# A change to a kernel

A Trainium2 kernel in raw Bass. Each change is traced through the code before it is run; then its result is given, and at the end why.

## The inputs

From the reference program:

~~~python
kernel_name = 'mk_gnn_resnorm_d2_gnn_r8_234b8b'
~~~

The reference program's inputs, by name, type and shape:

~~~text
x: float32 [6250, 128]
src: int32 [206250]
dst: int32 [206250]
edge_attr_128: float32 [206250, 128]
L0_gnn_eps: float32 []
L0_gnn_We: float32 [128, 128]
L0_gnn_be: float32 [128]
L0_gnn_W1: float32 [128, 128]
L0_gnn_b1: float32 [128]
L0_gnn_bn_g: float32 [128]
L0_gnn_bn_b: float32 [128]
L0_gnn_bn_rm: float32 [128]
L0_gnn_bn_rv: float32 [128]
L0_gnn_W2: float32 [128, 128]
L0_gnn_b2: float32 [128]
L0_gnn_ln_g: float32 [128]
L0_gnn_ln_b: float32 [128]
L1_gnn_W: float32 [128, 128]
L1_gnn_W_self: float32 [128, 128]
~~~

## The kernel

This version passes the check below. Parts that the changes do not touch are left out, as marked.

~~~python
import numpy as np
import concourse.bass as bass
from concourse import mybir
F32 = mybir.dt.float32
BF16 = mybir.dt.bfloat16
F16 = mybir.dt.float16
I32 = mybir.dt.int32
ALU = mybir.AluOpType
ACT = mybir.ActivationFunctionType
AX = mybir.AxisListType.X
P = 128
D = 128
J = 8
H = 2
JH = J // H
GE = P * J
W = 40
WW = 512
NT = 125
TC = 5
CN = NT * TC
QN = 8
QT = 4
QG = 4
HN = 50
CB = HN * QN
GW = QG * QN
DG = 10
HP = 10
NP_ = HN // HP
ROUND = 12582912.0
EPS = 1e-5
CH = (19, 8)
SQ = ((4, 15), (4,))
RT = ((6, 17), (6,))
def program(nc, x, src, dst, ea, eps, We, be, W1, b1, bn_g, bn_b, bn_rm, bn_rv, W2, b2, ln_g, ln_b,
            Wm, Wself, out):
    N = x.shape[0]
    E = src.shape[0]
    G = -(-E // GE)
    PAIRS = G // 2
    assert G == 2 * PAIRS and N % (2 * CN) == 0
    DUP = G * GE - E
    CPAIRS = N // (2 * CN)
    NW = -(-N // WW)
    NPAD = NW * WW
    assert NPAD >= N + W
    KT = E // P
    KREM = E - KT * P
    KC = -(-(KT + 1) // P)
    KPAD = KC * P
    KFULL = KT // P
    NQ = QG * G
    DC = 10
    assert HN * NT == N and DC * CN == N and DC * 2 * DG * GW >= N and NQ * QN >= N and KREM > 0
    x2_dram = nc.dram_tensor("x2_rows", (N, D), F32, kind="Internal").ap()
    counts = nc.dram_tensor("counts", (G, P, HN * GW), F16, kind="Internal").ap()
    from contextlib import ExitStack
    ctx = ExitStack()
    with ctx:
        def sb(name, shape, dt=F32):
            return ctx.enter_context(nc.sbuf_tensor(name, shape, dt))
        def ps(name, shape):
            return ctx.enter_context(nc.psum_tensor(name, shape, F32))
        def sem(name):
            return ctx.enter_context(nc.semaphore(name))
        acc = sb("acc", [P, NPAD])
        iota = sb("iota", [P, NPAD])
# ... lines 69 to 85 left out
        be3 = sb("be3", [3, D], BF16)
        ones3 = sb("ones3", [3, P], BF16)
        reg = sb("reg", [P, 5760])
        Rh = [reg[:, n * 800:(n + 1) * 800].bitcast(BF16).rearrange("p (t c) -> p t c", t=QT) for n in range(2)]
        cbuf = [reg[:, 1600 + b * 800:2400 + b * 800].bitcast(F16).rearrange("p (t n) -> p t n", t=HN)
                for b in range(2)]
        Lh = [reg[:, 3200 + n * 256:3456 + n * 256].bitcast(BF16).rearrange("p (t c) -> p t c", t=QT)
              for n in range(2)]
        ea_sb = [reg[:, 3712 + b * 1024:4736 + b * 1024].rearrange("p (j d) -> p j d", j=J) for b in range(2)]
        z = reg[0:NT, 0:2560].rearrange("p (s t d) -> p s t d", s=4, t=TC)
        rest = reg[0:NT, 2560:3840].rearrange("p (s t d) -> p s t d", s=2, t=TC)
        hT = reg[:, 3840:4465].rearrange("p (t n) -> p t n", t=TC)
        aT = reg[:, 4480:5105].rearrange("p (t n) -> p t n", t=TC)
        srci = [sb(f"srci{b}", [P, J], I32) for b in range(2)]
        dsti = [sb(f"dsti{b}", [P, J], I32) for b in range(2)]
        xg = [sb(f"xg{b}", [P, J, D]) for b in range(2)]
        mix = sb("mix", [P, 9600])
        parts = mix[0:NT, :].bitcast(BF16).rearrange("p (s t d) -> p s t d", s=3, t=HN)
        lo_all = mix[:, 0:KPAD]
        kk_all = mix[:, KPAD:2 * KPAD]
        bq_all = mix[:, 2 * KPAD:3 * KPAD]
        at = 3 * KPAD
        eaT = [mix[:, at + h * 512:at + h * 512 + 512].rearrange("p (j e) -> p j e", j=JH) for h in range(H)]
        at += 1024
        pre = [mix[:, at + h * 512:at + h * 512 + 512].rearrange("p (j e) -> p j e", j=JH) for h in range(H)]
        at += 1024
        msg = [mix[:, at + h * 512:at + h * 512 + 512].rearrange("p (j e) -> p j e", j=JH) for h in range(H)]
        assert at + 1024 <= 9600
        big = sb("big", [P, 12800])
        drow = big[:, 0:KPAD]
        srow = big[:, KPAD:2 * KPAD]
        drow_i, srow_i = drow.bitcast(I32), srow.bitcast(I32)
        drow_f = big[:, 2 * KPAD:3 * KPAD]
        srow_f = big[:, 3 * KPAD:4 * KPAD]
        iota8 = big[:, 4 * KPAD:4 * KPAD + NQ]
        below = big[:, 4 * KPAD + NQ:4 * KPAD + NQ + KC * NQ // 2].bitcast(BF16).rearrange("p (c q) -> p c q", c=KC)
        assert 4 * KPAD + NQ + KC * NQ // 2 <= 12800
        piece = [big[:, k * 1600:(k + 1) * 1600].bitcast(F16).rearrange("p (g t n) -> p g t n", g=DG, t=HP)
                 for k in range(NP_)]
        whot = big[:, 0:J * WW].rearrange("p (j w) -> p j w", j=J)
        ones_col = sb("ones_col", [P, 1], BF16)
        starts = sb("starts", [1, NQ], I32)
        starts_f = sb("starts_f", [1, NQ])
        tab = sb("tab", [P, CB], F16)
        tab0 = sb("tab0", [P, P], F16)
        key = [sb(f"key{n}", [P, 2, QT]) for n in range(2)]
        found = sb("found", [P, QT])
        fcol = sb("fcol", [P, 2])
        rel = sb("rel", [P, J])
        relm = sb("relm", [P, 2, J])
# ... lines 136 to 150 left out
        psC2 = ps("psC", [P, 8, D])
        psN = psC2
        psC = [psC2[:, 4 * n:4 * n + 4, :].rearrange("p a b -> p (a b)")[:, 0:CB] for n in range(2)]
        psS = [psM2[0:1, 4 * n:4 * n + 4, :].rearrange("p a b -> p (a b)")[:, 0:NQ // 2] for n in range(2)]
        s_const = sem("s_const")
        s_ioc = sem("s_ioc")
# ... lines 157 to 170 left out
        s_rel = sem("s_rel")
        s_hot = sem("s_hot")
        s_seg = sem("s_seg")
        s_acc = sem("s_acc")
# ... lines 175 to 194 left out
        e_nm = sem("e_nm")
        e_bl = sem("e_bl")
        e_cnt = sem("e_cnt")
        e_st = sem("e_st")
        c_key = sem("c_key")
        c_hot = sem("c_hot")
        c_mm = sem("c_mm")
# ... lines 202 to 219 left out
        s_through = sem("s_through")
        s_acc0 = sem("s_acc0")
# ... lines 222 to 227 left out
        block = ctx.enter_context(nc.Block())
        def later(value):
            return not isinstance(value, int) or value > 0
        def edges(t, off):
            return t[bass.ds(off, GE)].rearrange("(p j) -> p j", j=J)
        def attrs(off):
            return ea[bass.ds(off, GE), :].rearrange("(p j) d -> p (j d)", j=J)
        def group_offset(i, b, last):
            return E - GE if last and b == 1 else i * (2 * GE) + b * GE
        def node_rows(t, c):
            return t[bass.ds(c * CN, CN), :].rearrange("(t p) d -> p t d", p=NT)
        SMALL = 3 + 2 + 6 + 3 + 1
        @block.sync
        def _(sp):
            sp.wait_ge(e_clr, 2)
            cut = KFULL * P * P
            for rows_i, t in ((drow_i, dst), (srow_i, src)):
                sp.dma_start(rows_i[:, 0:KFULL * P].rearrange("p (c e) -> p c e", c=KFULL),
                             t[0:cut].rearrange("(c p e) -> p c e", p=P, e=P)).then_inc(e_row, 16)
                sp.dma_start(rows_i[0:KT - KFULL * P, KFULL * P:KPAD],
                             t[cut:KT * P].rearrange("(p e) -> p e", e=P)).then_inc(e_row, 16)
                sp.dma_start(rows_i[KT - KFULL * P:KT - KFULL * P + 1, KFULL * P:KFULL * P + KREM],
                             t[KT * P:E].rearrange("(o e) -> o e", o=1)).then_inc(e_row, 16)
            for k, w in enumerate((We, W1, W2)):
                sp.dma_start(wrow[:, k, :], w).then_inc(s_const, 16)
            sp.dma_start(Wm_sb[:, :], Wm).then_inc(s_const, 16)
            sp.dma_start(Ws_sb[:, :], Wself).then_inc(s_const, 16)
            for k, v in enumerate((b1, bn_g, bn_b, bn_rm, bn_rv)):
                sp.dma_start(cols[:, k:k + 1], v.rearrange("(p o) -> p o", o=1)).then_inc(s_const, 16)
            sp.dma_start(cols[:, 5:6], eps.rearrange("(a o) -> a o", o=1).broadcast_to([P, 1])).then_inc(s_const, 16)
            for k, v in enumerate((b2, ln_g, ln_b)):
                sp.dma_start(rows[:, k, :], v.rearrange("(o d) -> o d", o=1).broadcast_to([P, D])).then_inc(s_const, 16)
            sp.dma_start(be_row[:, 0, :], be.rearrange("(o d) -> o d", o=1)).then_inc(s_const, 16)
            sp.wait_ge(s_prep, 5)
            for k in range(3):
                sp.dma_start(be3[k:k + 1, :], be_part[0:1, k, :]).then_inc(s_be, 16)
            def load(i, b, last):
                off = group_offset(i, b, last)
                if later(16 * J * i):
                    sp.wait_ge(s_xg[b], 16 * J * i)
                sp.sem_inc(s_through, 1)
                if later(2 * i + b - 1):
                    sp.wait_ge(s_acc, 2 * i + b - 1)
                sp.dma_start(srci[b][:, :], edges(src, off)).then_inc(s_ix[b], 16)
                sp.dma_start(dsti[b][:, :], edges(dst, off)).then_inc(s_ea[b], 16)
                if later(H * i):
                    sp.wait_ge(s_tr[b], H * i)
                sp.dma_start(ea_sb[b][:, :, :].rearrange("p j d -> p (j d)"), attrs(off)).then_inc(s_ea[b], 16)
# ... lines 276 to 282 left out
            def general_loads(l, sp_off, g):
                if later(g * NW):
                    sp.wait_ge(g_acc[l], g * NW)
                sp.dma_start(srci[0][:, :], edges(src, sp_off)).then_inc(g_in[l], 16)
                sp.dma_start(dsti[0][:, :], edges(dst, sp_off)).then_inc(g_in[l], 16)
                if l == 0:
                    sp.dma_start(ea_sb[0][:, :, :].rearrange("p j d -> p (j d)"), attrs(sp_off)).then_inc(g_in[l], 16)
            def general(l):
                sp.wait_ge((s_flag, s_flag2)[l], 1)
                v = sp.value_load((flag, flag2)[l][0:1, 0:1], min_val=0, max_val=1)
                with sp.If(v == 1):
                    general_loads(l, 0, 0)
                    with sp.Fori(1, G - 1) as g:
                        general_loads(l, g * GE, g)
                    general_loads(l, E - GE, G - 1)
# ... lines 298 to 300 left out
                def step(i):
                    for b in range(2):
                        c = i * 2 + b
                        if later(16 * i):
                            sp.wait_ge(n_out[l][b], 16 * i)
                        sp.dma_start(xc[b][:, :, :], node_rows(source, c)).then_inc(n_x[l][b], 16)
                    for b in range(2):
                        c = i * 2 + b
                        sp.wait_ge(n_ch[l], c * CH[l] + CH[l])
                        sp.dma_start(node_rows(target, c), oc[b][:, :, :]).then_inc(n_out[l][b], 16)
# ... lines 311 to 318 left out
            def dense_loads(c):
                for h in range(2):
                    for k in range(NP_):
                        if later(c * (2 * NP_) + (h * NP_ + k - NP_ + 1)):
                            sp.wait_ge(p_us, c * (2 * NP_) + (h * NP_ + k - NP_ + 1))
                        sp.dma_start(piece[k][:, :, :, :],
                                     counts[bass.ds(c * (2 * DG) + h * DG, DG), :, k * HP * GW:(k + 1) * HP * GW]
                                     .rearrange("g p (t n) -> p g t n", t=HP)).then_inc(p_ld[k], 16)
# ... lines 327 to 333 left out
        def _(pool):
# ... lines 335 to 337 left out
            pool.memset(ones_col[:, :], 1.0).then_inc(s_ioc, 1)
            pool.wait_ge(s_ioc, 4)
            pool.affine_select(out=ident[:, :], in_=ident[:, :], compare_op=ALU.not_equal, fill=1.0, base=0,
                               pattern=[[-1, P]], channel_multiplier=1).then_inc(s_ioc, 1)
            pool.affine_select(out=keep[:, :], in_=keep[:, :], compare_op=ALU.is_ge, fill=0.0, base=-DUP,
                               pattern=[[1, J]], channel_multiplier=J).then_inc(s_ioc, 1)
            pool.iota(iota[:, :], [[1, NPAD]], base=0, channel_multiplier=0,
                      allow_small_or_imprecise_dtypes=True).then_inc(s_ioc, 1)
            pool.iota(iota8, [[QN, NQ]], base=0, channel_multiplier=0,
                      allow_small_or_imprecise_dtypes=True).then_inc(s_ioc, 1)
            pool.iota(tab[:, :], [[1, CB]], base=1, channel_multiplier=0,
                      allow_small_or_imprecise_dtypes=True).then_inc(s_ioc, 1)
            pool.iota(tab0[:, :], [[1, P]], base=0, channel_multiplier=0,
                      allow_small_or_imprecise_dtypes=True).then_inc(s_ioc, 1)
            def gather(table, idx, rows_, signal):
                pool.sem_inc(s_through, 1)
                for j in range(J):
                    pool.indirect_dma_start(rows_[:, j, :], None, table,
                                            bass.IndirectOffsetOnAxis(ap=idx[:, j:j + 1], axis=0)).then_inc(signal, 16)
            def group(i, b):
                pool.wait_ge(s_ix[b], 16 * i + 16)
                if later(H * i):
                    pool.wait_ge(s_pre[b], H * i)
                gather(x[:, :], srci[b], xg[b], s_xg[b])
# ... lines 362 to 366 left out
            def general(l, table):
                pool.wait_ge((s_flag, s_flag2)[l], 1)
                v = pool.value_load((flag, flag2)[l][0:1, 0:1], min_val=0, max_val=1)
                with pool.If(v == 1):
                    def group(g):
                        pool.wait_ge(g_in[l], g * (48 - 16 * l) + (48 - 16 * l))
                        if later(g * NW):
                            pool.wait_ge(g_acc[l], g * NW)
                        gather(table, srci[0], xg[0], g_xg[l])
                    group(0)
                    with pool.Fori(1, G) as g:
                        group(g)
# ... lines 379 to 402 left out
        def _(act):
            act.wait_ge(s_prep, 7)
            nc.scalar.activation(bn_t[:, 1:2], bn_t[:, 0:1], ACT.Sqrt).then_inc(s_bn, 1)
            for n_, (out_, ps_) in enumerate(((srow[:, 0:J * P], psT2[:, :, :]),
                                              (srow[:, J * P:KPAD], psC2[:, 0:KC - J, :]),
                                              (drow[:, 0:J * P], psM2[:, :, :]),
                                              (drow[:, J * P:KPAD], psT2[:, 0:KC - J, :]))):
                act.wait_ge(e_tr, n_ + 1)
                nc.scalar.copy(out_.rearrange("p (c e) -> p c e", e=P), ps_).then_inc(e_cp, 1)
            def group(i, b):
                g = i * 2 + b
                for h in range(H):
                    act.wait_ge(s_tr[b], H * i + h + 1)
                    if later(4 * i + 2 * b):
                        act.wait_ge(s_mm, 4 * i + 2 * b)
                    nc.scalar.copy(eaT[h][:, :, :], psT[h][:, :, :]).then_inc(s_eaT, 1)
                if later(16 * i):
                    act.wait_ge(c_st[b], 16 * i)
                for q in range(QG):
                    act.wait_ge(c_mm, g * QG + (q + 1))
                    nc.scalar.copy(cbuf[b][:, :, q * QN:(q + 1) * QN],
                                   psC[q % 2].rearrange("p (t n) -> p t n", t=HN)).then_inc(c_ev, 1)
                for h in range(H):
                    act.wait_ge(s_pre[b], H * i + h + 1)
                    if later(2 * i + b):
                        act.wait_ge(s_seg, 2 * i + b)
                    nc.scalar.activation(msg[h][:, :, :], pre[h][:, :, :], ACT.Relu).then_inc(s_msg, 1)
                act.wait_ge(c_ev, g * QG + QG)
                act.dma_start(counts[bass.ds(g, 1), :, :].rearrange("g p f -> (g p) f"),
                              cbuf[b][:, :, :].rearrange("p t n -> p (t n)")).then_inc(c_st[b], 16)
# ... lines 433 to 440 left out
                def general_group(g):
                    for h in range(H):
                        act.wait_ge(g_tr, g * H + (h + 1))
                        if later(g * H):
                            act.wait_ge(g_mm, g * H)
                        nc.scalar.copy(eaT[h][:, :, :], psT[h][:, :, :]).then_inc(g_eaT, 1)
                    for h in range(H):
                        act.wait_ge(g_pre, g * H + (h + 1))
                        if later(g * NW):
                            act.wait_ge(g_seg[0], g * NW)
                        nc.scalar.activation(msg[h][:, :, :], pre[h][:, :, :], ACT.Relu).then_inc(g_msg, 1)
# ... lines 452 to 454 left out
            def step(c):
                act.wait_ge(n_h1, c + 1)
                if later(c):
                    act.wait_ge(n_h2[0], c)
                nc.scalar.activation(aT[:, :, :], psT_node, ACT.Relu, bias=bn_bias[:, :],
                                     scale=bn_scale[:, :]).then_inc(n_a1, 1)
                for k in range(2):
                    act.wait_ge(n_ch[0], c * CH[0] + SQ[0][k])
                    nc.scalar.activation(z[:, 1, :, :], z[:, 0, :, :], ACT.Square).then_inc(n_sq[0], 1)
                    act.wait_ge(n_ch[0], c * CH[0] + RT[0][k])
                    nc.scalar.activation(st[:, 4, :], st[:, 3, :], ACT.Sqrt).then_inc(n_sq[0], 1)
# ... lines 466 to 468 left out
            def dense(c):
                for h in range(2):
                    act.wait_ge(p_us, c * (2 * NP_) + NP_ * (h + 1))
                    nc.scalar.copy(acc[:, bass.ds(c * (2 * DG * GW) + h * DG * GW, DG * GW)],
                                   psA[h][:, 0:DG * GW]).then_inc(p_ev, 1)
# ... lines 474 to 476 left out
            def step(c):
                act.wait_ge(n_xT[1], c + 1)
                if later(c):
                    act.wait_ge(n_h2[1], c)
                nc.scalar.copy(aT[:, :, :], psN_node).then_inc(n_aT, 1)
                act.wait_ge(n_ch[1], c * CH[1] + SQ[1][0])
                nc.scalar.activation(z[:, 1, :, :], z[:, 0, :, :], ACT.Square).then_inc(n_sq[1], 1)
                act.wait_ge(n_ch[1], c * CH[1] + RT[1][0])
                nc.scalar.activation(st[:, 4, :], st[:, 3, :], ACT.Sqrt).then_inc(n_sq[1], 1)
# ... lines 486 to 489 left out
        def _(dve):
            nc.vector.memset(drow_i, -1).then_inc(e_clr, 1)
            nc.vector.memset(srow_i, -1).then_inc(e_clr, 1)
            nc.vector.memset(acc[:, :], 0.0).then_inc(s_acc0, 1)
            nc.vector.memset(found[:, :], 0.0).then_inc(s_acc0, 1)
            nc.vector.memset(vmax[:, :], 0.0).then_inc(s_acc0, 1)
            nc.vector.memset(vmin[:, :], 0.0).then_inc(s_acc0, 1)
            dve.wait_ge(s_const, 16 * SMALL)
            n = [0]
            def prep(ins):
                n[0] += 1
                ins.then_inc(s_prep, 1)
                dve.wait_ge(s_prep, n[0])
# ... lines 503 to 513 left out
            prep(nc.vector.scalar_tensor_tensor(out=bn_bias[:, :], in0=bn_t[:, 3:4], scalar=bn_scale[:, :],
                                                in1=cols[:, 2:3], op0=ALU.mult, op1=ALU.add))
            dve.wait_ge(s_ioc, 10)
            prep(nc.vector.tensor_scalar(keep1[:, :], keep[:, :], -1.0, None, ALU.add))
            dve.wait_ge(s_wT, 1)
            for k, t in enumerate((WeT, W1T, W2T)):
                nc.vector.tensor_copy(t[:, :], psT[0][:, k, :]).then_inc(s_ready, 1)
            dve.wait_ge(s_acc0, 4)
            dve.wait_ge(e_row, 96)
            nc.vector.tensor_copy(srow_f, srow_i).then_inc(e_f, 1)
            nc.vector.tensor_copy(drow_f, drow_i).then_inc(e_f, 1)
            dve.wait_ge(e_f, 2)
            dve.wait_ge(s_ioc, 10)
            for c in range(KC):
                nc.vector.tensor_scalar(below[:, c, :], iota8, drow_f[:, c * P:c * P + 1], None,
                                        ALU.is_gt).then_inc(e_bl, 1)
            m = [0]
            def number(ins):
                m[0] += 1
                ins.then_inc(e_nm, 1)
                dve.wait_ge(e_nm, m[0])
            dve.wait_ge(e_cp, 2)
            number(nc.vector.tensor_scalar(lo_all, srow, 1.0 / NT, 0.5 / NT - 0.5, ALU.mult, ALU.add))
            number(nc.vector.tensor_scalar(kk_all, lo_all, ROUND, None, ALU.add))
            number(nc.vector.tensor_scalar(kk_all, kk_all, -ROUND, None, ALU.add))
            number(nc.vector.scalar_tensor_tensor(out=lo_all, in0=kk_all, scalar=-float(NT), in1=srow,
                                                  op0=ALU.mult, op1=ALU.add))
            dve.wait_ge(e_cp, 4)
            number(nc.vector.tensor_scalar(srow, drow, 1.0 / QN, 0.5 / QN - 0.5, ALU.mult, ALU.add))
            number(nc.vector.tensor_scalar(srow, srow, ROUND, None, ALU.add))
            number(nc.vector.tensor_scalar(bq_all, srow, -ROUND, None, ALU.add))
            number(nc.vector.scalar_tensor_tensor(out=drow, in0=bq_all, scalar=-float(QN), in1=drow,
                                                  op0=ALU.mult, op1=ALU.add))
            number(nc.vector.scalar_tensor_tensor(out=kk_all, in0=kk_all, scalar=float(QN), in1=drow,
                                                  op0=ALU.mult, op1=ALU.add))
            number(nc.vector.tensor_scalar(kk_all, kk_all, 1.0, None, ALU.add))
            dve.wait_ge(e_cnt, 1)
            for n_ in range(2):
                nc.vector.tensor_scalar(starts_f[:, n_ * (NQ // 2):(n_ + 1) * (NQ // 2)], psS[n_],
                                        -float(KPAD - KT), 0.0, ALU.add, ALU.max).then_inc(e_st, 1)
            dve.wait_ge(e_st, 2)
            nc.vector.tensor_scalar(starts[:, :], starts_f[:, :], float(KT + 1 - QT), None,
                                    ALU.min).then_inc(e_st, 1)
            dve.wait_ge(e_st, 3)
            def block(g, q):
                n_ = q % 2
                dve.sem_inc(s_through, 1)
                first = dve.value_load(starts[0:1, bass.ds(g * QG + q, 1)], min_val=0, max_val=KT + 1 - QT)
                if later(g * QG + (q - 1)):
                    dve.wait_ge(c_mm, g * QG + (q - 1))
                    dve.wait_ge(c_hot, g * QG + (q - 1))
                nc.vector.tensor_copy(key[n_][:, 0, :], lo_all[:, bass.ds(first, QT)]).then_inc(c_key, 1)
                nc.vector.scalar_tensor_tensor(out=key[n_][:, 1, :], in0=bq_all[:, bass.ds(first, QT)],
                                               scalar=iota[:, bass.ds(g * QG + q, 1)],
                                               in1=kk_all[:, bass.ds(first, QT)],
                                               op0=ALU.is_equal, op1=ALU.mult).then_inc(c_key, 1)
                dve.wait_ge(c_key, g * (3 * QG) + (3 * q + 2))
                nc.vector.scalar_tensor_tensor(out=found[:, :], in0=key[n_][:, 1, :], scalar=1.0, in1=found[:, :],
                                               op0=ALU.min, op1=ALU.add).then_inc(c_key, 1)
                for t in range(QT):
                    nc.vector.tensor_scalar(Lh[n_][:, t, :], tab0[:, :], key[n_][:, 0, t:t + 1], None, ALU.is_equal)
                    ins = nc.vector.tensor_scalar(Rh[n_][:, t, :], tab[:, :], key[n_][:, 1, t:t + 1], None,
                                                  ALU.is_equal)
                ins.then_inc(c_hot, 1)
                dve.wait_ge(c_key, g * (3 * QG) + (3 * q + 3))
            hot_in1 = iota[:, 0:W].unsqueeze(1).broadcast_to([P, J, W])
            def base_of(idx):
                dve.sem_inc(s_through, 1)
                return dve.value_load(idx[0:1, 0:1], min_val=0, max_val=N - 1)
            def masked(where, signal):
                nc.vector.tensor_mul(relm[:, 0, :], where, keep[:, :]).then_inc(signal, 1)
                dve.wait_ge(signal, 1)
                nc.vector.tensor_add(relm[:, 1, :], relm[:, 0, :], keep1[:, :]).then_inc(signal, 1)
                dve.wait_ge(signal, 2)
                return relm[:, 1, :]
            def add(g, b):
                base = base_of(dsti[b])
                dve.wait_ge(s_seg, g + 1)
                if later(g):
                    dve.wait_ge(s_acc, g)
                nc.vector.tensor_add(acc[:, bass.ds(base, W)], acc[:, bass.ds(base, W)],
                                     psA[0][:, 0:W]).then_inc(s_acc, 1)
            def group(i, b, last):
                g = i * 2 + b
                dve.wait_ge(s_ea[b], 32 * i + 32)
                base = base_of(dsti[b])
                if later(g):
                    dve.wait_ge(s_hot, g)
                nc.vector.tensor_scalar(rel[:, :], dsti[b][:, :], iota[:, bass.ds(base, 1)], None,
                                        ALU.subtract).then_inc(s_rel, 1)
                dve.wait_ge(s_rel, g * 3 + 1)
                nc.vector.tensor_tensor(vmax[:, :], vmax[:, :], rel[:, :], ALU.max).then_inc(s_rel, 1)
                nc.vector.tensor_tensor(vmin[:, :], vmin[:, :], rel[:, :], ALU.min).then_inc(s_rel, 1)
                dve.wait_ge(s_rel, g * 3 + 3)
                for q in range(QG):
                    block(g, q)
                    if q == 1:
                        if later(g):
                            add(g - 1, 1 - b)
                        where = masked(rel[:, :], s_mask) if last and b == 1 else rel[:, :]
                        nc.vector.tensor_tensor(hot[:, :, :], where.unsqueeze(2).broadcast_to([P, J, W]), hot_in1,
                                                ALU.is_equal).then_inc(s_hot, 1)
                dve.wait_ge(s_xg[b], 16 * J * i + 16 * J)
                if later(2 * g):
                    dve.wait_ge(s_msg, 2 * g)
                for h in range(H):
                    dve.wait_ge(s_mm, g * 2 + (h + 1))
                    nc.vector.tensor_add(pre[h][:, :, :], psM[h][:, :, :],
                                         xg[b][:, h * JH:(h + 1) * JH, :]).then_inc(s_pre[b], 1)
# ... lines 623 to 626 left out
                    group(i, b, False)
            for b in range(2):
                group(PAIRS - 1, b, True)
            add(G - 1, 1)
            k = [0]
            def chk(ins):
                k[0] += 1
                ins.then_inc(s_chk, 1)
                dve.wait_ge(s_chk, k[0])
# ... lines 636 to 670 left out
            def general(l):
                dve.wait_ge((s_flag, s_flag2)[l], 1)
                v = dve.value_load((flag, flag2)[l][0:1, 0:1], min_val=0, max_val=1)
                with dve.If(v == 1):
                    nc.vector.memset(acc[:, :], 0.0).then_inc(g_z[l], 1)
                    dve.wait_ge(g_z[l], 1)
                    general_group(l, 0, False)
                    with dve.Fori(1, G - 1) as g:
                        general_group(l, g, False)
                    general_group(l, G - 1, True)
                    dve.wait_ge(g_acc[l], G * NW)
# ... lines 682 to 686 left out
            def chain(l, c):
                k = [0]
                def link(ins):
                    k[0] += 1
                    ins.then_inc(n_ch[l], 1)
                    dve.wait_ge(n_ch[l], c * CH[l] + k[0])
                    return k[0]
                return link
            def per_row(col):
                return st[:, col, :].unsqueeze(2).broadcast_to([NT, TC, D])
# ... lines 697 to 708 left out
            def param(k):
                return rows[0:NT, k, :].unsqueeze(1).broadcast_to([NT, TC, D])
# ... lines 711 to 760 left out
        def _(pe):
# ... lines 762 to 773 left out
                    ins = nc.tensor.transpose(out_[:, c - c0, :], in_[:, c * P:(c + 1) * P], ident[:, :])
                ins.then_inc(e_tr, 1)
            pe.wait_ge(e_cp, 3)
            pe.wait_ge(e_bl, KC)
            for c in range(KC):
                for n_ in range(2):
                    ins = nc.tensor.matmul(psS[n_], ones_col[:, :], below[:, c, n_ * (NQ // 2):(n_ + 1) * (NQ // 2)],
                                           start=c == 0, stop=c == KC - 1)
            ins.then_inc(e_cnt, 1)
            pe.wait_ge(e_cp, 4)
            pe.wait_ge(e_st, 2)
            pe.wait_ge(s_be, 48)
            def block(g, q):
                pe.wait_ge(c_hot, g * QG + (q + 1))
                if later(g * QG + (q - 1)):
                    pe.wait_ge(c_ev, g * QG + (q - 1))
                for t in range(QT):
                    ins = nc.tensor.matmul(psC[q % 2], Lh[q % 2][:, t, :], Rh[q % 2][:, t, :], start=t == 0,
                                           stop=t == QT - 1)
                ins.then_inc(c_mm, 1)
            def transpose_group(b, signal):
                for h in range(H):
                    for j in range(JH):
                        ins = nc.tensor.transpose(psT[h][:, j, :], ea_sb[b][:, h * JH + j, :], ident[:, :])
                    ins.then_inc(signal, 1)
            def project(h, signal):
                nc.tensor.matmul(psM[h][:, :, :], ones3[:, :], be3[:, :].unsqueeze(1).broadcast_to([3, JH, D]),
                                 start=True, stop=False)
                for j in range(JH):
                    ins = nc.tensor.matmul(psM[h][:, j, :], eaT[h][:, j, :], WeT[:, :], start=False,
                                           stop=j == JH - 1)
                ins.then_inc(signal, 1)
            def group(i, b):
                g = i * 2 + b
                pe.wait_ge(s_ea[b], 32 * i + 32)
                if later(2 * g):
                    pe.wait_ge(s_eaT, 2 * g)
                transpose_group(b, s_tr[b])
                block(g, 0)
                if later(H * (i + b)):
                    pe.wait_ge(s_pre[1 - b], H * (i + b))
                for h in range(H):
                    pe.wait_ge(s_eaT, g * 2 + (h + 1))
                    project(h, s_mm)
                for q in range(1, QG):
                    block(g, q)
                pe.wait_ge(s_hot, g + 1)
                if later(g):
                    pe.wait_ge(s_acc, g)
                for h in range(H):
                    pe.wait_ge(s_msg, g * 2 + (h + 1))
                    for j in range(JH):
                        ins = nc.tensor.matmul(psA[0][:, 0:W], msg[h][:, j, :], hot[:, h * JH + j, :],
                                               start=h + j == 0, stop=h * JH + j == J - 1)
                ins.then_inc(s_seg, 1)
# ... lines 829 to 840 left out
                    def group(g):
                        if l == 0:
                            pe.wait_ge(g_in[l], g * 48 + 48)
                            if later(g * H):
                                pe.wait_ge(g_eaT, g * H)
                            transpose_group(0, g_tr)
                            if later(g * H):
                                pe.wait_ge(g_pre, g * H)
                            for h in range(H):
                                pe.wait_ge(g_eaT, g * H + (h + 1))
                                project(h, g_mm)
                            pe.wait_ge(g_msg, g * H + H)
                        else:
                            pe.wait_ge(g_xg[l], g * (16 * J) + 16 * J)
                        pe.sem_inc(s_through, 1)
                        with pe.Fori(0, NW) as w:
                            pe.wait_ge(g_hot[l], g * NW + w + 1)
                            for j in range(J):
                                rows_ = msg[j // JH][:, j % JH, :] if l == 0 else xg[0][:, j, :]
                                ins = nc.tensor.matmul(psA[0][:, :], rows_, whot[:, j, :], start=j == 0,
                                                       stop=j == J - 1)
                            ins.then_inc(g_seg[l], 1)
# ... lines 863 to 928 left out
_INS = ["x", "src", "dst", "edge_attr_128", "L0_gnn_eps", "L0_gnn_We", "L0_gnn_be", "L0_gnn_W1", "L0_gnn_b1",
        "L0_gnn_bn_g", "L0_gnn_bn_b", "L0_gnn_bn_rm", "L0_gnn_bn_rv", "L0_gnn_W2", "L0_gnn_b2", "L0_gnn_ln_g",
        "L0_gnn_ln_b", "L1_gnn_W", "L1_gnn_W_self"]
def kernel(**inputs):
# ... lines 933 to 936 left out
    for name in _INS:
# ... lines 938 to 941 left out
        args.append(nc.dram_tensor(f"in_{name}", a.shape, mybir.dt.from_np(a.dtype), kind="ExternalInput").ap())
    n = inputs["x"].shape[0]
    out = nc.dram_tensor("out_rows", (n, D), F32, kind="ExternalOutput").ap()
# ... lines 945 to 948 left out
~~~

## The check

Each version is built for the chip and then run in the instruction-level simulator with its race detector on. The run must end, and the outputs must be finite and agree with the reference within bounds. A version can fail by a data race, a semaphore race, a deadlock, NaN or inf, wrong values, a read of memory that it has not written, or a refusal by the build. The simulator fills memory that was never written with NaN and refuses most reads of bytes that still belong to an earlier tile.

## Change 1, to the kernel above

~~~diff
--- before.py
+++ after.py
@@ -20,7 +20,8 @@
 TC = 5
 CN = NT * TC
 QN = 8
-QT = 4
+QT = 3
+SH = 4
 QG = 4
 HN = 50
 CB = HN * QN
@@ -51,6 +52,11 @@
     KPAD = KC * P
     KFULL = KT // P
     NQ = QG * G
+    PLANE = 3 * KPAD
+    SE = P // SH
+    UPAD = SH * KPAD - (-(-E // SE))
+    UMAX = SH * (KT + 1 - QT) + SH - 1
+    SLOTS = 14
     DC = 10
     assert HN * NT == N and DC * CN == N and DC * 2 * DG * GW >= N and NQ * QN >= N and KREM > 0
     x2_dram = nc.dram_tensor("x2_rows", (N, D), F32, kind="Internal").ap()
@@ -86,14 +92,16 @@
         be3 = sb("be3", [3, D], BF16)
         ones3 = sb("ones3", [3, P], BF16)
         reg = sb("reg", [P, 5760])
-        Rh = [reg[:, n * 800:(n + 1) * 800].bitcast(BF16).rearrange("p (t c) -> p t c", t=QT) for n in range(2)]
+        Rh = [reg[:, n * 800:n * 800 + QT * CB // 2].bitcast(BF16).rearrange("p (t c) -> p t c", t=QT)
+              for n in range(2)]
         cbuf = [reg[:, 1600 + b * 800:2400 + b * 800].bitcast(F16).rearrange("p (t n) -> p t n", t=HN)
                 for b in range(2)]
-        Lh = [reg[:, 3200 + n * 256:3456 + n * 256].bitcast(BF16).rearrange("p (t c) -> p t c", t=QT)
+        Lh = [reg[:, 3200 + n * 256:3200 + n * 256 + QT * P // 2].bitcast(BF16).rearrange("p (c t) -> p c t", t=QT)
               for n in range(2)]
         ea_sb = [reg[:, 3712 + b * 1024:4736 + b * 1024].rearrange("p (j d) -> p j d", j=J) for b in range(2)]
         z = reg[0:NT, 0:2560].rearrange("p (s t d) -> p s t d", s=4, t=TC)
         rest = reg[0:NT, 2560:3840].rearrange("p (s t d) -> p s t d", s=2, t=TC)
+        below = [reg[:, n * NQ // 2:(n + 1) * NQ // 2].bitcast(BF16) for n in range(SLOTS)]
         hT = reg[:, 3840:4465].rearrange("p (t n) -> p t n", t=TC)
         aT = reg[:, 4480:5105].rearrange("p (t n) -> p t n", t=TC)
         srci = [sb(f"srci{b}", [P, J], I32) for b in range(2)]
@@ -101,9 +109,8 @@
         xg = [sb(f"xg{b}", [P, J, D]) for b in range(2)]
         mix = sb("mix", [P, 9600])
         parts = mix[0:NT, :].bitcast(BF16).rearrange("p (s t d) -> p s t d", s=3, t=HN)
-        lo_all = mix[:, 0:KPAD]
-        kk_all = mix[:, KPAD:2 * KPAD]
-        bq_all = mix[:, 2 * KPAD:3 * KPAD]
+        lo_f = mix[:, 0:KPAD]
+        kk_f = mix[:, KPAD:2 * KPAD]
         at = 3 * KPAD
         eaT = [mix[:, at + h * 512:at + h * 512 + 512].rearrange("p (j e) -> p j e", j=JH) for h in range(H)]
         at += 1024
@@ -112,24 +119,25 @@
         msg = [mix[:, at + h * 512:at + h * 512 + 512].rearrange("p (j e) -> p j e", j=JH) for h in range(H)]
         assert at + 1024 <= 9600
         big = sb("big", [P, 12800])
-        drow = big[:, 0:KPAD]
-        srow = big[:, KPAD:2 * KPAD]
+        num = big[:, 0:SH * PLANE // 2].bitcast(F16)
+        drow, srow, drow_f, srow_f = (acc[:, k * KPAD:(k + 1) * KPAD] for k in range(4))
         drow_i, srow_i = drow.bitcast(I32), srow.bitcast(I32)
-        drow_f = big[:, 2 * KPAD:3 * KPAD]
-        srow_f = big[:, 3 * KPAD:4 * KPAD]
-        iota8 = big[:, 4 * KPAD:4 * KPAD + NQ]
-        below = big[:, 4 * KPAD + NQ:4 * KPAD + NQ + KC * NQ // 2].bitcast(BF16).rearrange("p (c q) -> p c q", c=KC)
-        assert 4 * KPAD + NQ + KC * NQ // 2 <= 12800
+        assert 4 * KPAD <= NPAD and SH * PLANE // 2 <= 12800
         piece = [big[:, k * 1600:(k + 1) * 1600].bitcast(F16).rearrange("p (g t n) -> p g t n", g=DG, t=HP)
                  for k in range(NP_)]
         whot = big[:, 0:J * WW].rearrange("p (j w) -> p j w", j=J)
         ones_col = sb("ones_col", [P, 1], BF16)
+        iota16 = sb("iota16", [P, NQ], F16)
+        fb = sb("fb", [P, KC * SH])
         starts = sb("starts", [1, NQ], I32)
-        starts_f = sb("starts_f", [1, NQ])
+        starts_f = mix[0:1, 2 * KPAD:2 * KPAD + NQ]
+        starts_k = mix[0:1, 2 * KPAD + NQ:2 * KPAD + 2 * NQ]
+        starts_s = lo_f[0:1, 0:NQ]
+        bases = sb("bases", [1, G], I32)
         tab = sb("tab", [P, CB], F16)
-        tab0 = sb("tab0", [P, P], F16)
-        key = [sb(f"key{n}", [P, 2, QT]) for n in range(2)]
-        found = sb("found", [P, QT])
+        tab0 = sb("tab0", [P, P, QT], F16)
+        key = [sb(f"key{n}", [P, QG * QT]) for n in range(2)]
+        found = sb("found", [P, QG * QT])
         fcol = sb("fcol", [P, 2])
         rel = sb("rel", [P, J])
         relm = sb("relm", [P, 2, J])
@@ -195,6 +203,8 @@
         e_nm = sem("e_nm")
         e_bl = sem("e_bl")
         e_cnt = sem("e_cnt")
+        e_rot = sem("e_rot")
+        e_bs = sem("e_bs")
         e_st = sem("e_st")
         c_key = sem("c_key")
         c_hot = sem("c_hot")
@@ -248,6 +258,10 @@
                              t[cut:KT * P].rearrange("(p e) -> p e", e=P)).then_inc(e_row, 16)
                 sp.dma_start(rows_i[KT - KFULL * P:KT - KFULL * P + 1, KFULL * P:KFULL * P + KREM],
                              t[KT * P:E].rearrange("(o e) -> o e", o=1)).then_inc(e_row, 16)
+            sp.dma_start(bases[0:1, 0:G - 1].unsqueeze(2),
+                         dst[0:(G - 1) * GE].rearrange("(o g e) -> o g e", o=1, e=GE)[:, :, 0:1],
+                         allow_slow_non_contiguous=True).then_inc(e_bs, 16)
+            sp.dma_start(bases[0:1, G - 1:G], dst[E - GE:E - GE + 1].rearrange("(o e) -> o e", o=1)).then_inc(e_bs, 16)
             for k, w in enumerate((We, W1, W2)):
                 sp.dma_start(wrow[:, k, :], w).then_inc(s_const, 16)
             sp.dma_start(Wm_sb[:, :], Wm).then_inc(s_const, 16)
@@ -265,10 +279,9 @@
                 off = group_offset(i, b, last)
                 if later(16 * J * i):
                     sp.wait_ge(s_xg[b], 16 * J * i)
-                sp.sem_inc(s_through, 1)
-                if later(2 * i + b - 1):
-                    sp.wait_ge(s_acc, 2 * i + b - 1)
                 sp.dma_start(srci[b][:, :], edges(src, off)).then_inc(s_ix[b], 16)
+                if later(6 * i + 3 * b - 3):
+                    sp.wait_ge(s_rel, 6 * i + (3 * b - 3))
                 sp.dma_start(dsti[b][:, :], edges(dst, off)).then_inc(s_ea[b], 16)
                 if later(H * i):
                     sp.wait_ge(s_tr[b], H * i)
@@ -343,11 +356,11 @@
                                pattern=[[1, J]], channel_multiplier=J).then_inc(s_ioc, 1)
             pool.iota(iota[:, :], [[1, NPAD]], base=0, channel_multiplier=0,
                       allow_small_or_imprecise_dtypes=True).then_inc(s_ioc, 1)
-            pool.iota(iota8, [[QN, NQ]], base=0, channel_multiplier=0,
+            pool.iota(iota16[:, :], [[1, NQ]], base=0, channel_multiplier=0,
                       allow_small_or_imprecise_dtypes=True).then_inc(s_ioc, 1)
             pool.iota(tab[:, :], [[1, CB]], base=1, channel_multiplier=0,
                       allow_small_or_imprecise_dtypes=True).then_inc(s_ioc, 1)
-            pool.iota(tab0[:, :], [[1, P]], base=0, channel_multiplier=0,
+            pool.iota(tab0[:, :, :], [[1, P], [0, QT]], base=0, channel_multiplier=0,
                       allow_small_or_imprecise_dtypes=True).then_inc(s_ioc, 1)
             def gather(table, idx, rows_, signal):
                 pool.sem_inc(s_through, 1)
@@ -409,6 +422,12 @@
                                               (drow[:, J * P:KPAD], psT2[:, 0:KC - J, :]))):
                 act.wait_ge(e_tr, n_ + 1)
                 nc.scalar.copy(out_.rearrange("p (c e) -> p c e", e=P), ps_).then_inc(e_cp, 1)
+            act.wait_ge(e_nm, 14)
+            for sh in range(1, SH):
+                k = sh * SE
+                act.dma_start(num[0:P - k, sh * PLANE:(sh + 1) * PLANE], num[k:P, 0:PLANE]).then_inc(e_rot, 16)
+                act.dma_start(num[P - k:P, sh * PLANE:(sh + 1) * PLANE].rearrange("p (a k) -> p a k", a=3)[:, :, 0:KPAD - 1],
+                              num[0:k, 0:PLANE].rearrange("p (a k) -> p a k", a=3)[:, :, 1:KPAD]).then_inc(e_rot, 16)
             def group(i, b):
                 g = i * 2 + b
                 for h in range(H):
@@ -490,7 +509,6 @@
         def _(dve):
             nc.vector.memset(drow_i, -1).then_inc(e_clr, 1)
             nc.vector.memset(srow_i, -1).then_inc(e_clr, 1)
-            nc.vector.memset(acc[:, :], 0.0).then_inc(s_acc0, 1)
             nc.vector.memset(found[:, :], 0.0).then_inc(s_acc0, 1)
             nc.vector.memset(vmax[:, :], 0.0).then_inc(s_acc0, 1)
             nc.vector.memset(vmin[:, :], 0.0).then_inc(s_acc0, 1)
@@ -518,76 +536,101 @@
             dve.wait_ge(s_wT, 1)
             for k, t in enumerate((WeT, W1T, W2T)):
                 nc.vector.tensor_copy(t[:, :], psT[0][:, k, :]).then_inc(s_ready, 1)
-            dve.wait_ge(s_acc0, 4)
             dve.wait_ge(e_row, 96)
             nc.vector.tensor_copy(srow_f, srow_i).then_inc(e_f, 1)
             nc.vector.tensor_copy(drow_f, drow_i).then_inc(e_f, 1)
             dve.wait_ge(e_f, 2)
-            dve.wait_ge(s_ioc, 10)
-            for c in range(KC):
-                nc.vector.tensor_scalar(below[:, c, :], iota8, drow_f[:, c * P:c * P + 1], None,
-                                        ALU.is_gt).then_inc(e_bl, 1)
             m = [0]
             def number(ins):
                 m[0] += 1
                 ins.then_inc(e_nm, 1)
                 dve.wait_ge(e_nm, m[0])
+            number(nc.vector.tensor_scalar(fb[:, :], drow_f.rearrange("p (u e) -> p u e", e=SE)[:, :, 0],
+                                           1.0 / QN, 0.5 / QN - 0.5, ALU.mult, ALU.add))
+            number(nc.vector.tensor_scalar(fb[:, :], fb[:, :], ROUND, None, ALU.add))
+            number(nc.vector.tensor_scalar(fb[:, :], fb[:, :], -ROUND, None, ALU.add))
+            dve.wait_ge(s_ioc, 10)
+            for n_ in range(KC * SH):
+                if n_ >= SLOTS:
+                    dve.wait_ge(e_cnt, n_ - SLOTS + 1)
+                nc.vector.tensor_scalar(below[n_ % SLOTS], iota16[:, :], fb[:, n_:n_ + 1], None,
+                                        ALU.is_gt).then_inc(e_bl, 1)
+            numv = num[:, 0:PLANE]
             dve.wait_ge(e_cp, 2)
-            number(nc.vector.tensor_scalar(lo_all, srow, 1.0 / NT, 0.5 / NT - 0.5, ALU.mult, ALU.add))
-            number(nc.vector.tensor_scalar(kk_all, lo_all, ROUND, None, ALU.add))
-            number(nc.vector.tensor_scalar(kk_all, kk_all, -ROUND, None, ALU.add))
-            number(nc.vector.scalar_tensor_tensor(out=lo_all, in0=kk_all, scalar=-float(NT), in1=srow,
+            number(nc.vector.tensor_scalar(lo_f, srow, 1.0 / NT, 0.5 / NT - 0.5, ALU.mult, ALU.add))
+            number(nc.vector.tensor_scalar(kk_f, lo_f, ROUND, None, ALU.add))
+            number(nc.vector.tensor_scalar(kk_f, kk_f, -ROUND, None, ALU.add))
+            number(nc.vector.scalar_tensor_tensor(out=numv[:, 0:KPAD], in0=kk_f, scalar=-float(NT), in1=srow,
                                                   op0=ALU.mult, op1=ALU.add))
             dve.wait_ge(e_cp, 4)
             number(nc.vector.tensor_scalar(srow, drow, 1.0 / QN, 0.5 / QN - 0.5, ALU.mult, ALU.add))
             number(nc.vector.tensor_scalar(srow, srow, ROUND, None, ALU.add))
-            number(nc.vector.tensor_scalar(bq_all, srow, -ROUND, None, ALU.add))
-            number(nc.vector.scalar_tensor_tensor(out=drow, in0=bq_all, scalar=-float(QN), in1=drow,
+            number(nc.vector.tensor_scalar(srow, srow, -ROUND, None, ALU.add))
+            number(nc.vector.tensor_copy(numv[:, 2 * KPAD:3 * KPAD], srow))
+            number(nc.vector.scalar_tensor_tensor(out=drow, in0=srow, scalar=-float(QN), in1=drow,
                                                   op0=ALU.mult, op1=ALU.add))
-            number(nc.vector.scalar_tensor_tensor(out=kk_all, in0=kk_all, scalar=float(QN), in1=drow,
+            number(nc.vector.scalar_tensor_tensor(out=kk_f, in0=kk_f, scalar=float(QN), in1=drow,
                                                   op0=ALU.mult, op1=ALU.add))
-            number(nc.vector.tensor_scalar(kk_all, kk_all, 1.0, None, ALU.add))
-            dve.wait_ge(e_cnt, 1)
+            number(nc.vector.tensor_scalar(numv[:, KPAD:2 * KPAD], kk_f, 1.0, None, ALU.add))
+            nc.vector.memset(acc[:, :], 0.0).then_inc(s_acc0, 1)
+            dve.wait_ge(e_cnt, KC * SH)
             for n_ in range(2):
                 nc.vector.tensor_scalar(starts_f[:, n_ * (NQ // 2):(n_ + 1) * (NQ // 2)], psS[n_],
-                                        -float(KPAD - KT), 0.0, ALU.add, ALU.max).then_inc(e_st, 1)
+                                        -float(UPAD + 1), 0.0, ALU.add, ALU.max).then_inc(e_st, 1)
             dve.wait_ge(e_st, 2)
-            nc.vector.tensor_scalar(starts[:, :], starts_f[:, :], float(KT + 1 - QT), None,
-                                    ALU.min).then_inc(e_st, 1)
-            dve.wait_ge(e_st, 3)
-            def block(g, q):
+            w_ = [2]
+            def start(ins):
+                w_[0] += 1
+                ins.then_inc(e_st, 1)
+                dve.wait_ge(e_st, w_[0])
+            start(nc.vector.tensor_scalar(starts_f, starts_f, float(UMAX), None, ALU.min))
+            start(nc.vector.tensor_scalar(starts_k, starts_f, 1.0 / SH, 0.5 / SH - 0.5, ALU.mult, ALU.add))
+            start(nc.vector.tensor_scalar(starts_k, starts_k, ROUND, None, ALU.add))
+            start(nc.vector.tensor_scalar(starts_k, starts_k, -ROUND, None, ALU.add))
+            start(nc.vector.scalar_tensor_tensor(out=starts_s, in0=starts_k, scalar=-float(SH), in1=starts_f,
+                                                 op0=ALU.mult, op1=ALU.add))
+            start(nc.vector.scalar_tensor_tensor(out=starts[:, :], in0=starts_s, scalar=float(PLANE), in1=starts_k,
+                                                 op0=ALU.mult, op1=ALU.add))
+            dve.wait_ge(e_rot, 16 * 2 * (SH - 1))
+            dve.wait_ge(e_bs, 32)
+            dve.wait_ge(s_acc0, 4)
+            def keys(g, b):
+                dve.sem_inc(s_through, 1)
+                first = [dve.value_load(starts[0:1, bass.ds(g * QG + q, 1)], min_val=0,
+                                        max_val=(SH - 1) * PLANE + KT + 1 - QT) for q in range(QG)]
+                for q in range(QG):
+                    ins = nc.vector.scalar_tensor_tensor(
+                        out=key[b][:, q * QT:(q + 1) * QT], in0=num[:, bass.ds(first[q] + 2 * KPAD, QT)],
+                        scalar=iota[:, bass.ds(g * QG + q, 1)], in1=num[:, bass.ds(first[q] + KPAD, QT)],
+                        op0=ALU.is_equal, op1=ALU.mult)
+                ins.then_inc(c_key, 1)
+                dve.wait_ge(c_key, g * 2 + 1)
+                nc.vector.scalar_tensor_tensor(out=found[:, :], in0=key[b][:, :], scalar=1.0, in1=found[:, :],
+                                               op0=ALU.min, op1=ALU.add).then_inc(c_key, 1)
+                return first
+            def block(g, b, q, first):
                 n_ = q % 2
-                dve.sem_inc(s_through, 1)
-                first = dve.value_load(starts[0:1, bass.ds(g * QG + q, 1)], min_val=0, max_val=KT + 1 - QT)
                 if later(g * QG + (q - 1)):
                     dve.wait_ge(c_mm, g * QG + (q - 1))
-                    dve.wait_ge(c_hot, g * QG + (q - 1))
-                nc.vector.tensor_copy(key[n_][:, 0, :], lo_all[:, bass.ds(first, QT)]).then_inc(c_key, 1)
-                nc.vector.scalar_tensor_tensor(out=key[n_][:, 1, :], in0=bq_all[:, bass.ds(first, QT)],
-                                               scalar=iota[:, bass.ds(g * QG + q, 1)],
-                                               in1=kk_all[:, bass.ds(first, QT)],
-                                               op0=ALU.is_equal, op1=ALU.mult).then_inc(c_key, 1)
-                dve.wait_ge(c_key, g * (3 * QG) + (3 * q + 2))
-                nc.vector.scalar_tensor_tensor(out=found[:, :], in0=key[n_][:, 1, :], scalar=1.0, in1=found[:, :],
-                                               op0=ALU.min, op1=ALU.add).then_inc(c_key, 1)
+                nc.vector.tensor_tensor(Lh[n_], tab0[:, :, :],
+                                        num[:, bass.ds(first[q], QT)].unsqueeze(1).broadcast_to([P, P, QT]),
+                                        ALU.is_equal)
                 for t in range(QT):
-                    nc.vector.tensor_scalar(Lh[n_][:, t, :], tab0[:, :], key[n_][:, 0, t:t + 1], None, ALU.is_equal)
-                    ins = nc.vector.tensor_scalar(Rh[n_][:, t, :], tab[:, :], key[n_][:, 1, t:t + 1], None,
-                                                  ALU.is_equal)
+                    ins = nc.vector.tensor_scalar(Rh[n_][:, t, :], tab[:, :], key[b][:, q * QT + t:q * QT + t + 1],
+                                                  None, ALU.is_equal)
                 ins.then_inc(c_hot, 1)
-                dve.wait_ge(c_key, g * (3 * QG) + (3 * q + 3))
             hot_in1 = iota[:, 0:W].unsqueeze(1).broadcast_to([P, J, W])
-            def base_of(idx):
+            def base_of(g):
                 dve.sem_inc(s_through, 1)
-                return dve.value_load(idx[0:1, 0:1], min_val=0, max_val=N - 1)
+                return dve.value_load(bases[0:1, bass.ds(g, 1)], min_val=0, max_val=N - 1)
             def masked(where, signal):
                 nc.vector.tensor_mul(relm[:, 0, :], where, keep[:, :]).then_inc(signal, 1)
                 dve.wait_ge(signal, 1)
                 nc.vector.tensor_add(relm[:, 1, :], relm[:, 0, :], keep1[:, :]).then_inc(signal, 1)
                 dve.wait_ge(signal, 2)
                 return relm[:, 1, :]
-            def add(g, b):
-                base = base_of(dsti[b])
+            def add(g):
+                base = base_of(g)
                 dve.wait_ge(s_seg, g + 1)
                 if later(g):
                     dve.wait_ge(s_acc, g)
@@ -596,7 +639,7 @@
             def group(i, b, last):
                 g = i * 2 + b
                 dve.wait_ge(s_ea[b], 32 * i + 32)
-                base = base_of(dsti[b])
+                base = base_of(g)
                 if later(g):
                     dve.wait_ge(s_hot, g)
                 nc.vector.tensor_scalar(rel[:, :], dsti[b][:, :], iota[:, bass.ds(base, 1)], None,
@@ -605,11 +648,12 @@
                 nc.vector.tensor_tensor(vmax[:, :], vmax[:, :], rel[:, :], ALU.max).then_inc(s_rel, 1)
                 nc.vector.tensor_tensor(vmin[:, :], vmin[:, :], rel[:, :], ALU.min).then_inc(s_rel, 1)
                 dve.wait_ge(s_rel, g * 3 + 3)
+                first = keys(g, b)
                 for q in range(QG):
-                    block(g, q)
+                    block(g, b, q, first)
                     if q == 1:
                         if later(g):
-                            add(g - 1, 1 - b)
+                            add(g - 1)
                         where = masked(rel[:, :], s_mask) if last and b == 1 else rel[:, :]
                         nc.vector.tensor_tensor(hot[:, :, :], where.unsqueeze(2).broadcast_to([P, J, W]), hot_in1,
                                                 ALU.is_equal).then_inc(s_hot, 1)
@@ -627,7 +671,7 @@
                     group(i, b, False)
             for b in range(2):
                 group(PAIRS - 1, b, True)
-            add(G - 1, 1)
+            add(G - 1)
             k = [0]
             def chk(ins):
                 k[0] += 1
@@ -774,12 +818,12 @@
                     ins = nc.tensor.transpose(out_[:, c - c0, :], in_[:, c * P:(c + 1) * P], ident[:, :])
                 ins.then_inc(e_tr, 1)
             pe.wait_ge(e_cp, 3)
-            pe.wait_ge(e_bl, KC)
-            for c in range(KC):
+            for c in range(KC * SH):
+                pe.wait_ge(e_bl, c + 1)
                 for n_ in range(2):
-                    ins = nc.tensor.matmul(psS[n_], ones_col[:, :], below[:, c, n_ * (NQ // 2):(n_ + 1) * (NQ // 2)],
-                                           start=c == 0, stop=c == KC - 1)
-            ins.then_inc(e_cnt, 1)
+                    ins = nc.tensor.matmul(psS[n_], ones_col[:, :], below[c % SLOTS][:, n_ * (NQ // 2):(n_ + 1) * (NQ // 2)],
+                                           start=c == 0, stop=c == KC * SH - 1)
+                ins.then_inc(e_cnt, 1)
             pe.wait_ge(e_cp, 4)
             pe.wait_ge(e_st, 2)
             pe.wait_ge(s_be, 48)
@@ -788,7 +832,7 @@
                 if later(g * QG + (q - 1)):
                     pe.wait_ge(c_ev, g * QG + (q - 1))
                 for t in range(QT):
-                    ins = nc.tensor.matmul(psC[q % 2], Lh[q % 2][:, t, :], Rh[q % 2][:, t, :], start=t == 0,
+                    ins = nc.tensor.matmul(psC[q % 2], Lh[q % 2][:, :, t], Rh[q % 2][:, t, :], start=t == 0,
                                            stop=t == QT - 1)
                 ins.then_inc(c_mm, 1)
             def transpose_group(b, signal):
~~~

### Trace

1. The diff in order.
- Constants: `QT` goes from 4 to 3, `SH = 4` and `SLOTS = 14` are new, and `PLANE`, `SE`, `UPAD`, `UMAX` are derived.
- `reg`: `Rh` and `Lh` shrink, `Lh` is laid out `p c t`, and `below` becomes 14 slots of `NQ // 2` words from offset 0.
- `mix`: `lo_f`, `kk_f`, `starts_f`, `starts_k`, `starts_s`. `big`: `num`, fp16. `acc`: `drow`, `srow`, `drow_f`, `srow_f`.
- New tensors `iota16`, `fb`, `bases`; `tab0`, `key`, `found` are reshaped; new semaphores `e_rot`, `e_bs`.
- SP: two DMAs into `bases`; `load` drops its `s_acc` wait and gates `dsti` on `s_rel`.
- Pool: iotas retargeted. ACT: six rotation DMAs after `e_nm` 14.
- DVE: `acc` memset moved, a slot loop for `below`, numbering into `num`, start arithmetic, `keys`/`block`, `base_of(g)`.
- PE: 52 counting steps, each raising `e_cnt`; `Lh` read with a stride.

2. Sizes. HN * NT gives N = 6250, so NW = 13 and NPAD = 6656. `4 * KPAD <= NPAD` allows KPAD up to 1664. E = 200000 fits every printed assert: KT = 1562, KREM = 64, KC = 13, KPAD = 1664, G = 196, NQ = 784. Then `num` takes 4 * 4992 / 2 = 9984 words of 12800. `starts_k` ends at 3328 + 1568 = 4896, below `at` = 4992. A `below` slot is 392 words and 14 slots end at 5488 of 5760. NQ * QN >= N forces NQ of at least 782, so 14 slots reach at least about 5474 whatever E is.

3. Numbering. Does `e_nm` 14 match? The calls are 3 for `fb`, 4 for the source half and 7 for the destination half, total 14, with the `numv[:, KPAD:2 * KPAD]` write last. ACT therefore rotates finished data. Values in fp16 are small integers (at most some hundreds), hence exact.

4. Rotation holes. For `sh` = 1 rows 96..127 of the plane get columns 0..KPAD-2 only, leaving column 1663 unwritten. A read window ends at KT + 1 - QT + QT - 1 = 1562, so the hole is never read. `e_rot` is awaited at 16 * 2 * 3 = 96, six DMAs of 16; closed.

5. `acc` as scratch. Are `drow` and the others free when `acc` is cleared? The memset follows `dve.wait_ge(e_cp, 4)` and fourteen waited `number` calls. The four ACT copies consume all the PE transposes of `srow_f` and `drow_f`, so those reads are finished too. First accumulation comes after `s_acc0` 4.

6. Start chain. The two PSUM reads raise `e_st` to 2, then six `start` calls wait on 3..8. `starts_s` reuses `lo_f` columns after their last read. `starts` = shift * 4992 + k, at most 14976 + 1560, equal to the declared `max_val`. No trouble there.

7. `keys` and `block`. `key[b]` is rewritten by group g after group g-2's tests read it on the same queue, which the Trainium skill calls strict FIFO for VectorE, with many waited instructions between. `key` is read after `c_key` 2g + 1; two increments per group agree. `Lh`/`Rh` rewriting waits `c_mm` for the block two before: at g = 0, q = 2 the wait is 1; at g = 1, q = 0 it is 3. The DVE comparisons feed PE through `c_hot`, raised by the last of three `Rh` writes.

8. `dsti`. For g = 2i + b the wait is `s_rel >= 3(g - 1)`. At g = 2 it asks for 3, all three increments of group 0, whose subtraction is the last reader of `dsti[0]` now that `base_of` reads `bases`. `bases` is written by two DMAs, and `e_bs` 32 precedes its first use. The race on `dsti` that the dropped `s_acc` wait might open is thus covered.

9. `below` slots in `reg`. DVE writes slot `n_ % 14` for `n_` = 0..51. At `n_` = 14 it waits `e_cnt` 1, at 51 it waits 38; PE raises `e_cnt` once per step after reading the slot. Within this pair the ring is ordered. `Rh`, `Lh` and `cbuf` are first written after `e_cnt` 52 (ACT's `cbuf` write follows `c_mm`, hence `c_hot`).

10. What else lives in words 0..5488? `ea_sb` covers 3712..4736 and 4736..5760. Slot 9 is 3528..3920, slot 10 is 3920..4312, slot 11 is 4312..4704, slot 12 is 4704..5096, slot 13 is 5096..5488. Slots 9 to 13 lie wholly or partly on both `ea_sb` buffers. Before the change `below` was in `big`, so no such overlap existed.

11. Who orders the first `ea_sb` loads? In `load(0, 0, ...)` the line `if later(H * i): sp.wait_ge(s_tr[b], H * i)` is skipped, since H * 0 = 0. The same holds for `load(0, 1, ...)`; its `s_rel` condition is 6 * 0 + 3 - 3 = 0, also skipped. The last printed wait on SP before `load` is `sp.wait_ge(s_prep, 5)`, which DVE satisfies during its weight preparation, ahead of `dve.wait_ge(e_row, 96)` and of every `below` write. SP then issues the three `be3` DMAs without waiting for them and moves on to the loads. Lines 276 to 282, which call `load`, are left out; the diff adds nothing there, and `e_cnt` in the old version guarded another tensor.

12. Other direction: does DVE or PE wait for those loads before touching `below`? DVE's first printed `s_ea` wait is in `group`, after the start chain; PE's is in its `group`, after the counting loop and `s_be`. `e_row` and `e_bs` count different DMAs, and the skill says that DMAs on the same queue are not ordered in their writes. So the DMA write of `ea_sb[0]` and `ea_sb[1]` and DVE's writes and PE's reads of slots 9 to 13 are unordered.

13. Effect. If the load lands first, `below` data replace edge attributes in columns 3712..5488 and group 0 and 1 project garbage. If it lands between DVE's write and PE's read, the counts are wrong. Both follow from the same unordered accesses, and the race detector sees the pair whichever lands first.

14. Weighing. Remaining places closed: numbering, rotation, starts, keys, `dsti`. The one fault is the new `below` ring lying over `ea_sb`, whose first loads are not held back until the counting finishes. The forecast is a data race in SBUF, met in the prologue; wrong values would be its consequence.

Verdict before the run: it fails with a data race (chance of passing: 5 in 100).

### Result

The version failed with a data race.

~~~text
RaceCondition: Single-core race (core 0)
WRITE(reg) without proper synchronization with prior op WRITE(reg) that updates s_ea0 to 32, but this WRITE only waited on s_ea0 >= 0. The prior op is SDMA packets on HWDGE queue of SP (qSPDynamicHW) engines 0,1,2,3,4,5,6,7,8,9,10,11,12,13,14,15 (#28 on engine 0).
Prior Instruction I-82 :  SP DMACopy out=[dt.float32@reg_set+3712:[[5760, 128], [1, 1024]]] in=[dt.float32@in_edge_attr_128_set:[[1024, 128], [1, 1024]]] queue=qSPDynamicHW mode=Copy oob_is_err=True cce_op=AluOpType.bypass single_packet=False ant_dge_precooked=True  update:S[s_ea0]+=16
Current Instruction I-1205 : DVE TensorScalarPtr out=[dt.bfloat16@reg_set+7272:[[11520, 128], [1, 808]]] in=[dt.float16@iota16_set:[[808, 128], [1, 808]], dt.float32@fb_set+9:[[52, 128], [1, 1]]] op0=AluOpType.is_gt reverse0=False op1=AluOpType.bypass reverse1=False apply_transpose=False is_tensor_scalar_addr=False is_scalar_tensor_tensor=False is_tensor_tensor_scan=False negate_second_output=False  update:S[e_bl]++1
~~~

## Trying a fix

Steps 10 to 12 found it. `reg_set+7272` is the DVE output in 2-byte elements, hence word 3636, slot 9 of 404 words; `fb_set+9` is its counter. The SP load I-82 fills words 3712 to 4735, `ea_sb[0]`, raising `s_ea0`; DVE waited for 0.

~~~diff
--- before.py
+++ after.py
@@ -57,5 +57,5 @@
     UPAD = SH * KPAD - (-(-E // SE))
     UMAX = SH * (KT + 1 - QT) + SH - 1
-    SLOTS = 14
+    SLOTS = 9
     DC = 10
     assert HN * NT == N and DC * CN == N and DC * 2 * DG * GW >= N and NQ * QN >= N and KREM > 0
~~~

With NQ = 808, nine slots end at word 3636, below 3712 where `ea_sb` begins, so neither early edge attribute load touches the ring. DVE now first stalls at `n_` = 9 and PE frees each slot through `e_cnt`; PE starts counting without needing more than `e_bl` 1, as before. `Rh`, `Lh` and `cbuf` still follow `e_cnt` 52. What remains is a later fault that this race stopped short of, in `keys`, the rotation or the left-out lines. Chance of passing: 85 in 100.

The patched version passed the check.

The pass confirms that a nine-slot ring clear of both `ea_sb` buffers ends the race and still drains; the patched version was not run on a chip. It cures the fault by separating the bytes and adds no wait to the loads. It gives up five slots, so DVE can write fewer `below` blocks ahead of PE. Another place is SP, after the `be3` DMAs: `sp.wait_ge(e_cnt, KC * SH)` would keep 14 slots but hold the loads back.

## Why change 1 failed

Where an engine's buffer and a DMA destination share bytes, waits or explicit drains must order the engine's accesses and the DMA's write, directly or through a chain. In the earlier kernel `below` was in `big`, clear of these loads.

A chip could give wrong values too. The Trainium skill (architecture page) has engines synchronise only through semaphores, so late `below` writes can overwrite edge attributes, and a load landing before PE's read can spoil the counts.

The trace in hindsight. Step 10 with steps 11 and 12 decided it. Their argument holds, but the slot bounds of step 10 and the 5488 of step 13 carry the width assumed in step 2 and are off.

Step 2 assumed "E = 200000", giving `G` 196 and 392-word slots; the message shows `NQ` 808, so `G` is 202, slots are 404 words and fourteen end at 5656. Recounted, `starts_k` ends at 3328 + 1616 = 4944, still under 4992, and slots 9 to 13 still meet `ea_sb`, as the floor of 5474 had already ensured. `fb` of 52 columns confirms `KC` 13 and `KPAD` 1664.

With `G` 202, E exceeds 201 * 1024 = 205824 and is at most 206848; as `KREM > 0`, `KT` is at least 1608 and at most 1615. The 1562 of step 4 and the 1560 of step 6 are too low, though a window ending at `KT` still misses column 1663.

Step 11 leaned on the left-out lines calling `load`; the message settles that the load was unordered. The pass of the patched version supports the closing of steps 3 to 9 in the simulator.

To carry over. When scratch is moved into a shared region, compute the range that its slots cover and compare it with everything else that uses the region. Where bytes overlap, find the waits that order the accesses, also for the first-trip loads whose `later(...)` guards skip the wait.
